# A change to a kernel

A Trainium2 kernel in raw Bass. Each change is traced through the code before it is run; then its result is given, and at the end why.

## The inputs

From the reference program:

~~~python
kernel_name = 'mk_xattn_ffn_d1_seqx_r8_ce7f29'
~~~

The reference program's inputs, by name, type and shape:

~~~text
x: float32 [8, 256, 128]
ctx_1024: float32 [8, 256, 128]
L0_xattn_Wq: float32 [128, 128]
L0_xattn_Wk: float32 [128, 128]
L0_xattn_Wv: float32 [128, 128]
L0_xattn_Wo: float32 [128, 128]
L0_xattn_bq: float32 [128]
L0_xattn_bk: float32 [128]
L0_xattn_bv: float32 [128]
L0_xattn_bo: float32 [128]
L0_ffn_shared_up: float32 [2, 64, 128]
L0_ffn_shared_down: float32 [2, 128, 64]
L0_ffn_routed_up: float32 [16, 64, 128]
L0_ffn_routed_down: float32 [16, 128, 64]
L0_ffn_router_w: float32 [16, 128]
~~~

## The kernel

This version passes the check below. Parts that the changes do not touch are left out, as marked.

~~~python
from contextlib import ExitStack
import numpy as np
import concourse.bass as bass
from concourse import mybir
F32 = mybir.dt.float32
F32R = mybir.dt.float32r
BF16 = mybir.dt.bfloat16
U32 = mybir.dt.uint32
ALU = mybir.AluOpType
ACT = mybir.ActivationFunctionType
AX = mybir.AxisListType.X
P = 128
BANK = 512
class Turn:
    def __init__(self, at, first, batches):
        self.at, self.first, self.batches = at, first, batches
    def batch(self, lag):
        c = self.at - lag
        return None if isinstance(c, int) and not 0 <= c < self.batches else c
    def side(self, lag):
        return (self.first - lag) % 2
def count(n):
    return max(n, 0) if isinstance(n, int) else n
def xattn_moe_kernel(nc, x, ctx_t, wq_t, wk_t, wv_t, wo_t, bq, bk, bv, bo, sup_t, rup_t, sdown, rdown, router_t,
                     ident, ident_bf, future, spread, expert_no, head_rows, out):
    NB, S, E = x.shape
    T = NB * S
    H, DH = 16, 8
    QB = S // P
    G, J = 4, 4
    UNITS = 12
    NR, TOPK = router_t.shape[1], 4
    NCH = (sup_t.shape[1] + rup_t.shape[1]) // P
    NTT = T // P
    NCT = T // BANK
    PAIRS = ((0, 3), (0, 4), (0, 5), (1, 3), (1, 4), (2, 3))
    MROWS, MROW0 = 2, 96
    VW = 32
    VSTEP = VW // DH
    LAST_LAG = 4
    X_PARTS = ((0, 2), (2, 4), (4, 8), (8, 12), (12, 16))
    QK_TICK = 1
    x_v = x.rearrange("b (t p) e -> p (b t) e", p=P)
    out_v = out.rearrange("b (t p) e -> p (b t) e", p=P)
    with ExitStack() as stack:
        def sb(name, shape, dt):
            return stack.enter_context(nc.sbuf_tensor("sb_" + name, shape, dt))
        def sem(name):
            return stack.enter_context(nc.semaphore("s_" + name))
        psum = stack.enter_context(nc.psum_tensor("psum", [P, 8, BANK], F32))
        BANK_M, MB, BANK_S, SB, BANK_PV, BANK_A, BANK_B = 0, 3, 3, 2, 5, 6, 7
        id_f = sb("id_f", [P, P], F32)
# ... lines 53 to 75 left out
        x2 = sb("x2", [P, NTT, E], F32)
# ... lines 77 to 121 left out
        UP_BANKS, NF = 3, 4
        DOWN_LAG = 3
        gel = [probs[2 * (n // 3)][:, BANK * (n % 3):BANK * (n % 3) + BANK] for n in range(NF + 1)]
        hid = [probs[2 * (n // 3) + 1][:, BANK * (n % 3):BANK * (n % 3) + BANK] for n in range(NF + 1)]
        buf = [k % NF for k in range(NCH - 1)] + [NF]
        hid_h = [sb(f"hid_h{n}", [P, BANK], F32R) for n in range(NF + 1)]
        hid_l = [sb(f"hid_l{n}", [P, BANK], F32R) for n in range(NF + 1)]
        y_t = o_raw[:, 0:2, :].rearrange("p g q -> p (g q)")
        y = o_raw[:, 2:4, :].rearrange("p g (a e) -> p (g a) e", e=E)
        x_in = [sem(f"x_in{q}") for q in range(len(X_PARTS))]
        id_in, w_in, c_in, ff_in = sem("id_in"), sem("w_in"), sem("c_in"), sem("ff_in")
        mask_in = sem("mask_in")
        zero_set, half_set, ones_set, ones_in, v_ones_set = (sem("zero_set"), sem("half_set"), sem("ones_set"),
# ... lines 135 to 139 left out
        pads_set = sem("pads_set")
        w_hi, w_lo, spr_set = sem("w_hi"), sem("w_lo"), sem("spr_set")
        ctx_in = [sem(f"ctx_in{s}") for s in range(2)]
        qk_ps, qk_hi, qk_less = sem("qk_ps"), sem("qk_hi"), sem("qk_less")
        qk_mid, qk_lo = sem("qk_mid"), sem("qk_lo")
        op_in = [sem(f"op_in{h}") for h in range(2)]
        v_ps, v_read = sem("v_ps"), sem("v_read")
        m_ps, m_max = sem("m_ps"), sem("m_max")
        m_split, mt_ps, mt_read = sem("m_split"), sem("mt_ps"), sem("mt_read")
        m_in = [sem(f"m_in{h}") for h in range(2)]
        s_ps, s_exp, s_mask = sem("s_ps"), sem("s_exp"), sem("s_mask")
        pv_ps, pv_read = sem("pv_ps"), sem("pv_read")
        num_in, den_in, rden_in = sem("num_in"), sem("den_in"), sem("rden_in")
        den_inv, rden_ps, att_done, o_ps, x2_done = sem("den_inv"), sem("rden_ps"), sem("att_done"), sem("o_ps"), sem("x2_done")
        stats2, rstd2, xn2_done = sem("stats2"), sem("rstd2"), sem("xn2_done")
        xn2t_ps, xn2t_read, xh_done, xl_done = sem("xn2t_ps"), sem("xn2t_read"), sem("xh_done"), sem("xl_done")
        r_ps, r_exp, r_step = sem("r_ps"), sem("r_exp"), sem("r_step")
        g_step, g_last = sem("g_step"), sem("g_last")
        gt_ps, gt_read = sem("gt_ps"), sem("gt_read")
        u_ps, gate_ps, u_gelu, hid_done = sem("u_ps"), sem("gate_ps"), sem("u_gelu"), sem("hid_done")
        hid_hi, hid_lo, d_ps, d_read, y_ps, y_done = (sem("hid_hi"), sem("hid_lo"), sem("d_ps"), sem("d_read"),
                                                      sem("y_ps"), sem("y_done"))
        out_done, unused = sem("out_done"), sem("unused")
        RSTEPS = 11
        block = stack.enter_context(nc.Block())
        def attention(turn_of):
            for i in range(NB + LAST_LAG):
                turn_of(Turn(i, i, NB))
        early_units = ((8, 9, 10), (0, 1, 2, 3, 4, 6, 8, 9, 10), tuple(range(UNITS)))
        early = {at: m for m, at in enumerate([(NB + 1 + i, t) for i, units in enumerate(early_units) for t in units])}
        def early_chunk(turn, t):
            m = early.get((turn.at, t)) if isinstance(turn.at, int) else None
            return None if m is None else divmod(m, NCH)
        def late(turn, t):
            return t + 2 if turn.at >= NB + 2 else t
        def last_scores(turn):
            return isinstance(turn.at, int) and turn.at == NB + 1
        def exp_units(turn, t):
            return [n for n in (2 * t, 2 * t + 1) if n < UNITS] if last_scores(turn) else [t]
        def sums(turn, t):
            c2, c3 = turn.batch(2), turn.batch(3)
            if last_scores(turn):
                steps = {1: [(c3, 3)], 3: [(c2, 0)], 4: [(c2, 1)], 6: [(c2, 2)], 7: [(c2, 3)]}
            elif isinstance(turn.at, int) and turn.at > NB + 1:
                steps = {}
            else:
                steps = {1: [(c3, 3)], 5: [(c2, 0)], 8: [(c2, 1)], 11: [(c2, 2)]}
            return [(c, g) for c, g in steps.get(t, []) if c is not None]
        def sums_read(turn, t):
            c2, c3 = turn.batch(2), turn.batch(3)
            if last_scores(turn):
                steps = {1: [(c3, 1)], 5: [(c2, 0)], 8: [(c2, 1)]}
            elif isinstance(turn.at, int) and turn.at > NB + 1:
                steps = {}
            else:
                steps = {1: [(c3, 1)], 9: [(c2, 0)]}
            return [(c, n) for c, n in steps.get(t, []) if c is not None]
        def pairs(queue, side, half, *which):
            heads = slice(half * H // 2, (half + 1) * H // 2)
            rows = slice(half * P // 2, (half + 1) * P // 2)
            for n in which:
                a, b = PAIRS[n]
                row = n // 2 + 64 * (n % 2)
                queue.dma_start(qk_op[side][row:row + 32:4, heads, :, :], qk2[side][rows, a:b + 1:b - a, :])\
                    .then_inc(op_in[half], 16)
        def weight_piece(turn, t, unit):
            at = UNITS * (turn.at - 3) + t - 3
            if not 0 <= at < 2 * UNITS or at % 3 != unit:
                return None
            w = NCH * P // 4
            return at // UNITS, slice(w * (at % UNITS // 3), w * (at % UNITS // 3) + w)
        def projection(turn, t, unit):
            if isinstance(turn.at, int) and turn.at < 2:
                return {(0, unit): Turn(0, 0, NB), (0, UNITS - 1): Turn(1, 1, NB)}.get((turn.at, t))
            return turn if t == unit and turn.batch(0) is not None else None
# ... lines 215 to 221 left out
        def bank_free(turn, bank, step):
            order = users[bank]
            at = [u[0] for u in order].index(step)
            for back in range(1, 3 * len(order)):
                name, lag, reader, per, which = order[(at - back) % len(order)]
                c = Turn(turn.at - (0 if back <= at else 1 + (back - at - 1) // len(order)), 0, NB).batch(lag)
                if c is not None:
                    return reader, count(per * c + which)
            return None
        @block.sync
        def _(sp):
            def load_x(q):
                tiles = slice(*X_PARTS[q])
                sp.dma_start(x2[:, tiles, :], x_v[:, tiles, :]).then_inc(x_in[q], 16)
            def load_ctx(c):
                sp.wait_ge(v_ps, count(c - 2))
                sp.dma_start(ctx3[c % 3][:, :], ctx_t[:, c * S:(c + 1) * S]).then_inc(ctx_in[c % 2], 16)
            load_x(0)
            sp.dma_start(id_f[:, :], ident).then_inc(id_in, 16)
            def operands(c, side, half):
                if c < 2:
                    sp.wait_ge(zeros_set[side], 2)
                if c == 1:
                    sp.wait_ge(m_ps, 1)
                sp.wait_ge(s_ps, count(UNITS * (c - 2) + UNITS // 2 * (half + 1)))
                sp.wait_ge(qk_hi, 2 * c + 2)
                pairs(sp, side, half, 0)
                sp.wait_ge(qk_mid, c + 1)
                pairs(sp, side, half, 1, 3, 4)
                sp.wait_ge(qk_lo, c + 1)
                pairs(sp, side, half, 2, 5)
            def maxima(c, side, half):
                heads = slice(half * H // 2, (half + 1) * H // 2)
                sp.wait_ge(mt_read, count(2 * c + 1 + half))
                sp.dma_start(q_op[side][MROW0:MROW0 + MROWS, heads, :], m_t[half][:, :]).then_inc(m_in[half], 16)
            def turn_of(turn):
# ... lines 258 to 288 left out
                if c is not None:
                    sp.wait_ge(den_inv, count(c + 1))
                    sp.wait_ge(rden_ps, count(c))
                    sp.dma_start(rden_h[0:H, :], rden[:, :]).then_inc(rden_in, 16)
                c = turn.batch(0)
                if c is not None:
                    operands(c, turn.side(0), 0)
                c = turn.batch(1)
                if c is not None:
                    maxima(c, turn.side(1), 0)
                if turn.at == 2:
                    for dst, src in ((up_f[:, 0:P], sup_t), (up_f[:, P:NCH * P], rup_t), (dn_f[:, 0:E], sdown),
                                     (dn_f[:, E:NCH * E].rearrange("p (c h) -> p c h", h=E), rdown), (spr_b[:, :, :], spread)):
                        sp.dma_start(dst, src).then_inc(ff_in, 16)
            attention(turn_of)
            with sp.Fori(0, NCT) as n:
                sp.wait_ge(y_done, n + 2)
                sp.dma_start(out_v[:, bass.ds(n * (BANK // P), BANK // P), :], y).then_inc(out_done, 16)
            sp.wait_ge(out_done, 16 * (NCT + 1))
        @block.gpsimd
        def _(pool):
            nc.gpsimd.memset(zero[:, :], 0.0).then_inc(zero_set, 1)
            nc.gpsimd.memset(halfs[:, :], -0.5).then_inc(half_set, 1)
            def rstd_1(q):
                tiles = slice(*X_PARTS[q])
                pool.wait_ge(stats1, 2 * tiles.stop)
                nc.gpsimd.tensor_scalar(var1[:, tiles], mv1[:, tiles, 1], 1e-5, None, ALU.add).then_inc(rstd1, 1)
                pool.wait_ge(rstd1, 2 * q + 1)
                nc.gpsimd.tensor_tensor(rs1[:, tiles], var1[:, tiles], halfs[:, tiles], ALU.pow).then_inc(rstd1, 1)
            def lo_part(dst, full, high, n=slice(None)):
                return nc.gpsimd.tensor_tensor(dst[:, n], full[:, n], high[:, n].bitcast(F32), ALU.subtract)
            def select(c, t):
                g, u = divmod(t, 3)
                pool.wait_ge(s_exp, count(UNITS * c + t + 1))
                if u < 2:
                    v = probs[g][:, u * BANK:(u + 1) * BANK].rearrange("p (j q) -> p j q", j=2)[:, :, 0:P]
                else:
                    v = probs[g][:, J * S:J * S + J * P].rearrange("p (j q) -> p j q", j=J)
                nc.gpsimd.affine_select(out=v, in_=v, compare_op=ALU.is_ge, fill=0.0, base=0,
                                        pattern=[[0, v.shape[1]], [1, P]], channel_multiplier=-1).then_inc(s_mask, 1)
            def add_bo(q):
                tiles = slice(4 * q, 4 * q + 4)
                pool.wait_ge(xn_done, 4 * q + 4)
                pool.wait_ge(bo_done, 1)
                nc.gpsimd.tensor_tensor(x2[:, tiles, :], x2[:, tiles, :],
                                        bo_sb[:, :].unsqueeze(1).to_broadcast([P, 4, E]), ALU.add).then_inc(resid, 1)
            def project(turn):
                c = turn.batch(0)
                qk = qk2[turn.side(0)]
                pool.wait_ge(qk_mid, count(c + 1))
                nc.gpsimd.tensor_tensor(qk[:, 2:6:3, :], qk_res[:, :, :], qk[:, 1:5:3, :], ALU.subtract).then_inc(qk_lo, 1)
            def split_gates(c):
                pool.wait_ge(r_step, RSTEPS * (c + 1))
                nc.gpsimd.tensor_copy(g_parts[:, :, 0, :], gate[:, :, :]).then_inc(g_step, 1)
                pool.wait_ge(g_step, c + 1)
                nc.gpsimd.tensor_tensor(g_parts[:, :, 1, :], gate[:, :, :], g_parts[:, :, 0, :].bitcast(F32), ALU.subtract)\
                    .then_inc(g_last, 1)
            def turn_of(turn):
                for t in range(UNITS):
                    c = turn.batch(4)
                    if t == 0 and c is not None:
                        pool.wait_ge(stats2, count(4 * c + 4))
                        nc.gpsimd.tensor_scalar(var2[:, :], mv2[:, :, 1], 1e-5, None, ALU.add).then_inc(rstd2, 1)
                        pool.wait_ge(rstd2, count(2 * c + 1))
                        nc.gpsimd.tensor_tensor(rs2[:, :], var2[:, :], halfs[:, 0:QB], ALU.pow).then_inc(rstd2, 1)
# ... lines 354 to 362 left out
                    if piece is not None:
                        which, cols = piece
                        pool.wait_ge(w_hi, 4 * which + cols.stop // (NCH * P // 4))
                        lo_part((up_l, dn_l)[which], (up_f, dn_f)[which], (up_h, dn_h)[which], cols).then_inc(w_lo, 1)
                    if (turn.at, t) in ((2, 2), (2, 5), (2, 8), (3, 8)):
                        add_bo(((2, 2), (2, 5), (2, 8), (3, 8)).index((turn.at, t)))
# ... lines 369 to 376 left out
                    if t == late(turn, 6) and c is not None:
                        pool.wait_ge(xh_done, count(c + 1))
                        nc.gpsimd.tensor_tensor(xl[:, bass.ds(c * S, S)], xn2_t[:, :],
                                                xh[:, bass.ds(c * S, S)].bitcast(F32), ALU.subtract).then_inc(xl_done, 1)
                if not isinstance(turn.at, int):
                    return
# ... lines 383 to 405 left out
        def _(act):
# ... lines 407 to 414 left out
            def gelu(n, k):
                at = n * NCH + k
                act.wait_ge(u_ps, at + 1)
                act.wait_ge(hid_done, count(at - NF + 1))
                nc.scalar.activation(gel[buf[k]], psum[:, k % UP_BANKS, :], ACT.Gelu).then_inc(u_gelu, 1)
            def high(n, k):
                at = n * NCH + k
                act.wait_ge(hid_done, at + 1)
                act.wait_ge(d_ps, count(at - NF + 1))
                nc.scalar.copy(hid_h[buf[k]][:, :], hid[buf[k]]).then_inc(hid_hi, 1)
            def read_d(n):
                act.wait_ge(d_ps, (n + 1) * NCH)
                act.wait_ge(y_ps, n + 1)
                nc.scalar.copy(y_t, psum[:, 5, :]).then_inc(d_read, 1)
            def chunk(n, k, first):
                gelu(n, k)
                if k > 0:
                    high(n, k - 1)
                elif not first:
                    high(n - 1, NCH - 1)
                if k == DOWN_LAG - 1 and not first:
                    read_d(n - 1)
            def read_gates(c):
                act.wait_ge(gt_ps, c + 1)
                nc.scalar.copy(gate_t[:, c * S:(c + 1) * S], psum[:, BANK_A, 0:S]).then_inc(gt_read, 1)
            def read_xn(q):
                act.wait_ge(xnt_ps, q + 1)
                a, b = X_PARTS[q]
                nc.scalar.copy(xn_t[:, P * a:P * b], psum[:, xn_bank[q], 0:P * (b - a)]).then_inc(xnt_read, 1)
            def read_pv(c, n):
                act.wait_ge(pv_ps, count(G * c + 2 * n + 2))
                act.wait_ge(num_in, count(16 * c))
                act.wait_ge(den_in, count(16 * c))
                nc.scalar.copy(o_raw[:, 2 * n:2 * n + 2, :].rearrange("p g q -> p (g q)"), psum[:, BANK_PV, :])\
                    .then_inc(pv_read, 1)
            def read_maxima(c, half):
                act.wait_ge(mt_ps, count(2 * c + 1 + half))
                act.wait_ge(m_in[half], count(16 * c))
                nc.scalar.copy(m_t[half][:, :], psum[0:MROWS * H // 2, BANK_B, 0:S // 2].bitcast(BF16)).then_inc(mt_read, 1)
            def project(turn):
                c = turn.batch(0)
                act.wait_ge(qk_ps, count(c + 1))
                for half in range(2):
                    act.wait_ge(op_in[half], count(96 * (c - 1)))
                if isinstance(c, int) and c == 0:
                    act.wait_ge(w_in, 64)
                for n, bias in enumerate((bq_sb, bk_sb)):
                    nc.scalar.activation(qk2[turn.side(0)][:, 3 * n, :], psum[:, BANK_A, S * n:S * n + S], ACT.Identity,
                                         bias=bias[:, :]).then_inc(qk_hi, 1)
            def turn_of(turn):
                for t in range(UNITS):
                    c = turn.batch(2)
                    for n in exp_units(turn, t) if c is not None else []:
                        g, u = divmod(n, 3)
                        act.wait_ge(s_ps, count(UNITS * c + n + 1))
                        nc.scalar.activation(probs[g][:, u * BANK:(u + 1) * BANK], psum[:, BANK_S + n % SB, :], ACT.Exp,
                                             scale=float(DH) ** -0.5).then_inc(s_exp, 1)
# ... lines 472 to 474 left out
                    if piece is not None:
                        which, cols = piece
                        act.wait_ge(ff_in, 16 * 5)
                        nc.scalar.copy((up_h, dn_h)[which][:, cols], (up_f, dn_f)[which][:, cols]).then_inc(w_hi, 1)
                    if turn.at == 5 and t in (2, 4, 7, 9):
                        if t == 2:
                            act.wait_ge(pads_set, 3)
                        cols = slice(2 * (2, 4, 7, 9).index(t), 2 * (2, 4, 7, 9).index(t) + 2)
                        nc.scalar.copy(spr[0:2 * NR, P * cols.start:P * cols.stop],
                                       spr_b[0:2 * NR, cols, :].rearrange("p c e -> p (c e)")).then_inc(spr_set, 1)
                    for c, n in sums_read(turn, t):
                        read_pv(c, n)
# ... lines 487 to 490 left out
                    if t == late(turn, 3) and c is not None:
                        act.wait_ge(xn2t_ps, count(c + 1))
                        nc.scalar.copy(xn2_t[:, :], psum[:, BANK_B, 0:S]).then_inc(xn2t_read, 1)
                        nc.scalar.copy(xh[:, bass.ds(c * S, S)], psum[:, BANK_B, 0:S]).then_inc(xh_done, 1)
                    c = turn.batch(1)
                    if t == 7 and c is not None:
                        read_maxima(c, 0)
                    c = turn.batch(4)
                    if t == late(turn, 7) and c is not None:
                        act.wait_ge(r_step, count(RSTEPS * c + 5))
                        nc.scalar.activation(ex[:, :, :], lgm[:, :, :], ACT.Exp).then_inc(r_exp, 1)
                    c = turn.batch(1)
                    if t == 10 and c is not None:
                        act.wait_ge(v_ps, count(c + 1))
                        act.wait_ge(pv_ps, count(G * (c - 1)))
                        if isinstance(c, int) and c < 2:
                            act.wait_ge(v_ones_set, 2)
                        nc.scalar.copy(v_op[turn.side(1)][:, :, :, 0:VW:VSTEP],
                                       psum[:, BANK_A, 0:QB * P].rearrange("p (a h d) -> p a h d", a=QB, h=H)).then_inc(v_read, 1)
                    c = turn.batch(4)
                    if t == 11 and c is not None and turn.at < NB + 2:
                        read_gates(c)
                    if (turn.at, t) == (NB + 3, 2):
                        read_gates(NB - 2)
                    if isinstance(turn.at, int) and (turn.at, t) in xn_units:
                        read_xn(xn_units[turn.at, t])
                    if (turn.at, t) == (0, 9):
                        act.wait_ge(zeros_set[0], 2)
                        act.wait_ge(qk_hi, 2)
                        pairs(act, 0, 1, 0)
                    at = early_chunk(turn, t)
                    if at == (1, 0):
                        act.wait_ge(num_in, 16 * NB)
                        act.wait_ge(den_in, 16 * NB)
                    if at is not None:
                        chunk(*at, at[0] == 0)
                if turn.at == 0:
                    act.wait_ge(qk_mid, 1)
                    pairs(act, 0, 1, 1, 3, 4)
                    act.wait_ge(qk_lo, 1)
                    pairs(act, 0, 1, 2, 5)
            read_xn(0)
            attention(turn_of)
            for m in range(len(early), NCT * NCH):
                chunk(*divmod(m, NCH), False)
                if divmod(m, NCH) == (NCT - 2, NCH - 2):
                    read_gates(NB - 1)
            high(NCT - 1, NCH - 1)
            read_d(NCT - 1)
        @block.vector
        def _(dve):
            def gated(n, k):
                at = n * NCH + k
                dve.wait_ge(u_gelu, at + 1)
                dve.wait_ge(hid_lo, count(at - NF + 1))
                if k == 0:
                    nc.vector.tensor_copy(hid[buf[k]], gel[buf[k]]).then_inc(hid_done, 1)
                else:
                    dve.wait_ge(gate_ps, (NCH - 1) * n + k)
                    nc.vector.tensor_tensor(hid[buf[k]], gel[buf[k]], psum[:, 3 + k % 2, :], ALU.mult)\
                        .then_inc(hid_done, 1)
            def low(n, k):
                at = n * NCH + k
                dve.wait_ge(hid_hi, at + 1)
                dve.wait_ge(d_ps, count(at - NF + 1))
                nc.vector.tensor_tensor(hid_l[buf[k]][:, :], hid[buf[k]], hid_h[buf[k]][:, :].bitcast(F32),
                                        ALU.subtract).then_inc(hid_lo, 1)
            def finish(n):
                dve.wait_ge(y_ps, n + 2)
                dve.wait_ge(out_done, 16 * (n + 1))
                nc.vector.tensor_tensor(y, psum[:, BANK_B, :].rearrange("p (a e) -> p a e", e=E),
                                        x2[:, bass.ds(n * (BANK // P), BANK // P), :], ALU.add).then_inc(y_done, 1)
            def chunk(n, k, first):
                gated(n, k)
                if k > 0:
                    low(n, k - 1)
                elif not first:
                    low(n - 1, NCH - 1)
                if (n, k) == (2, 0):
                    finish(0)
                if k == DOWN_LAG + 1 and n > 1:
                    finish(n - 1)
            def stats_1(q):
                tiles = range(*X_PARTS[q])
                dve.wait_ge(x_in[q], 16)
                for a in tiles:
                    nc.vector.bn_stats(st1[:, a, :], x2[:, a, :]).then_inc(stats1, 1)
                for n, a in enumerate(tiles):
                    dve.wait_ge(stats1, 2 * tiles[0] + n + 1)
                    nc.vector.bn_aggr(mv1[:, a, :], st1[:, a, :]).then_inc(stats1, 1)
                dve.wait_ge(stats1, 2 * tiles[-1] + 2)
            def apply_1(q):
                dve.wait_ge(rstd1, 2 * q + 2)
                for a in range(*X_PARTS[q]):
                    nc.vector.tensor_scalar(xn[:, a, :], x2[:, a, :], mv1[:, a, 0:1], rs1[:, a:a + 1],
                                            ALU.subtract, ALU.mult).then_inc(xn_done, 1)
            def split_maxima(c, side, half):
                heads = slice(half * H // 2, (half + 1) * H // 2)
                m = mx[side][:, :, heads]
                high, low = (m_parts[half][:, :, n, :] for n in range(2))
                if c == 0:
                    dve.wait_ge(pads_set, 2)
                dve.wait_ge(m_max, count(UNITS * c + UNITS // 2 * (half + 1)))
                dve.wait_ge(mt_ps, count(2 * c - 1 + half))
                nc.vector.tensor_scalar(high, m, -1.0, None, ALU.mult).then_inc(m_split, 1)
                dve.wait_ge(m_split, count(4 * c + 2 * half + 1))
                nc.vector.scalar_tensor_tensor(low, m, -1.0, high, ALU.mult, ALU.subtract).then_inc(m_split, 1)
            def choose(c, t):
                def after(n):
                    dve.wait_ge(r_step, count(RSTEPS * c + n))
# ... lines 601 to 615 left out
                if t == 8:
                    after(6)
                    nc.vector.tensor_reduce(chosen[:, :, :], is_top[:, :, :, :], AX, ALU.add).then_inc(r_step, 1)
                    dve.wait_ge(r_exp, count(c + 1))
                    nc.vector.tensor_reduce(exs[:, :], ex[:, :, :], AX, ALU.add).then_inc(r_step, 1)
                if t == 9:
                    after(8)
# ... lines 623 to 627 left out
            def project(turn):
                c = turn.batch(0)
                qk = qk2[turn.side(0)]
                dve.wait_ge(qk_lo, count(c))
                dve.wait_ge(qk_hi, count(2 * c + 2))
                for n, bias in enumerate((bq_sb, bk_sb)):
                    nc.vector.scalar_tensor_tensor(qk_res[:, n, :], psum[:, BANK_A, S * n:S * n + S], bias[:, :],
                                                   qk[:, 3 * n, :], ALU.add, ALU.subtract).then_inc(qk_less, 1)
                dve.wait_ge(qk_less, count(2 * c + 2))
                nc.vector.tensor_copy(qk[:, 1:5:3, :], qk_res[:, :, :]).then_inc(qk_mid, 1)
            def turn_of(turn):
                for t in range(UNITS):
                    c = turn.batch(1)
                    if c is not None:
                        g, u = divmod(t, 3)
                        dve.wait_ge(m_ps, count(UNITS * c + t + 1))
                        if u < 2:
                            src = psum[:, BANK_M + t % MB, :].rearrange("p (j k) -> p j k", j=2)
                            dst = mx[turn.side(1)][:, 1, J * g + 2 * u:J * g + 2 * u + 2]
                        else:
                            src = psum[:, BANK_M + t % MB, :].rearrange("p (j k) -> p j k", j=J)
                            dst = mx[turn.side(1)][:, 0, J * g:J * g + J]
                        nc.vector.tensor_reduce(dst, src, AX, ALU.max).then_inc(m_max, 1)
                        if t in (5, 11):
                            split_maxima(c, turn.side(1), t // 6)
# ... lines 653 to 675 left out
                    if t == 9 and c is not None:
                        dve.wait_ge(rden_ps, count(c + 1))
                        dve.wait_ge(num_in, count(16 * (c + 1)))
                        dve.wait_ge(o_ps, count(c))
                        nc.vector.tensor_tensor(att[:, :], psum[:, BANK_B, 0:S], num[:, :], ALU.mult).then_inc(att_done, 1)
                    c = turn.batch(3)
                    if t == 11 and c is not None:
                        dve.wait_ge(o_ps, count(c + 1))
                        dve.wait_ge(resid, c // 2 + 1)
                        rows = x2[:, bass.ds(c * QB, QB), :]
                        nc.vector.tensor_tensor(rows, psum[:, BANK_B, 0:QB * P].rearrange("p (a e) -> p a e", a=QB), rows,
                                                ALU.add).then_inc(x2_done, 1)
                        dve.wait_ge(x2_done, count(c + 1))
                        dve.wait_ge(rstd2, count(2 * c))
                        for a in range(QB):
                            nc.vector.bn_stats(st2[:, a, :], x2[:, bass.ds(c * QB + a, 1), :].rearrange("p a e -> p (a e)"))\
                                .then_inc(stats2, 1)
                        for a in range(QB):
# ... lines 694 to 701 left out
                        chunk(*at, at[0] == 0)
                if turn.at == 0:
                    stats_1(3)
                if turn.at == 1:
                    dve.wait_ge(bv_ps, 1)
                    nc.vector.tensor_tensor(bo_sb[:, :], bo_sb[:, :], psum[:, BANK_S, 0:E], ALU.add).then_inc(bo_done, 1)
            for side in range(2):
                nc.vector.memset(v_op[side][:, :, :, :], 1.0).then_inc(v_ones_set, 1)
            for q in range(2):
                stats_1(q)
                apply_1(q)
            attention(turn_of)
            for m in range(len(early), NCT * NCH):
                chunk(*divmod(m, NCH), False)
            low(NCT - 1, NCH - 1)
            finish(NCT - 1)
        @block.tensor
        def _(pe):
            mm = nc.tensor.matmul
            def wait_bank(turn, bank, step):
                got = bank_free(turn, bank, step)
                if got is not None:
                    pe.wait_ge(*got)
            def up(n, k):
                at = n * NCH + k
                cols = bass.ds(n * BANK, BANK)
                w = slice(P * k, P * k + P)
                pe.wait_ge(u_gelu, count(at - UP_BANKS + 1))
                mm(psum[:, k % UP_BANKS, :], up_h[:, w], xh[:, cols], start=True, stop=False)
                mm(psum[:, k % UP_BANKS, :], up_h[:, w], xl[:, cols], start=False, stop=False)
                mm(psum[:, k % UP_BANKS, :], up_l[:, w], xh[:, cols], start=False, stop=True).then_inc(u_ps, 1)
                if k > 0:
                    pe.wait_ge(hid_done, count(at - 1) if isinstance(at, int) else at - 1)
                    mm(psum[:, 3 + k % 2, :], spr[:, P * (k - 1):P * k], gate_t[:, cols], start=True, stop=True).then_inc(gate_ps, 1)
            def down(n, k):
                at = n * NCH + k
                w = slice(E * k, E * k + E)
                if k == 0:
                    pe.wait_ge(d_read, n)
                pe.wait_ge(hid_hi, at + 1)
                mm(psum[:, 5, :], dn_h[:, w], hid_h[buf[k]][:, :], start=(k == 0), stop=False)
                mm(psum[:, 5, :], dn_l[:, w], hid_h[buf[k]][:, :], start=False, stop=False)
                pe.wait_ge(hid_lo, at + 1)
                mm(psum[:, 5, :], dn_h[:, w], hid_l[buf[k]][:, :], start=False, stop=(k == NCH - 1)).then_inc(d_ps, 1)
            def transpose_y(n):
                pe.wait_ge(d_read, n + 1)
                pe.wait_ge(y_done, n + 1)
                for a in range(BANK // P):
                    last = nc.tensor.transpose(psum[:, BANK_B, P * a:P * a + P], y_t[:, P * a:P * a + P], id_f[:, :])
                last.then_inc(y_ps, 1)
            def chunk(n, k, first):
                up(n, k)
                if k >= DOWN_LAG:
                    down(n, k - DOWN_LAG)
                elif not first:
                    down(n - 1, NCH - DOWN_LAG + k)
                if n > 0 and k == (NCH - 1 if n == 1 else DOWN_LAG):
                    transpose_y(n - 1)
            def transpose_xn(q):
                a, b = X_PARTS[q]
                pe.wait_ge(xn_done, b)
                if q == 2:
                    pe.wait_ge(xnt_read, q - 1)
                if q > 2:
                    pe.wait_ge(mt_read, 2 * (q - 2))
                for n in range(b - a):
                    last = nc.tensor.transpose(psum[:, xn_bank[q], P * n:P * n + P], xn[:, a + n, :], id_f[:, :])
                last.then_inc(xnt_ps, 1)
            def max_unit(c, side, t):
                g, u = divmod(t, 3)
                if t % 6 == 0:
                    pe.wait_ge(op_in[t // 6], count(96 * (c + 1)))
                pe.wait_ge(m_max, count(UNITS * c + t - MB + 1))
                bank = psum[:, BANK_M + t % MB, :]
                if u < 2:
# ... lines 777 to 780 left out
                    for n, h in enumerate(heads):
                        last = mm(v[:, n, :], q_op[side][0:MROW0, h, P:2 * P], k_op[side][0:MROW0, h, :], start=False,
                                  stop=(n == 1), skip_group_check=True)
                else:
# ... lines 785 to 787 left out
                    for n in range(J):
                        last = mm(v[:, n, :], q_op[side][0:MROW0, J * g + n, 0:P], k_op[side][0:MROW0, J * g + n, 0:P],
                                  start=False, stop=(n == J - 1), skip_group_check=True)
                last.then_inc(m_ps, 1)
            def exp_unit(c, side, t):
                g, u = divmod(t, 3)
                if t % 6 == 0:
                    pe.wait_ge(m_in[t // 6], count(16 * (c + 1)))
                pe.wait_ge(s_exp, count(UNITS * c + t - SB + 1))
                if (c, t) == (0, 0):
                    pe.wait_ge(bo_done, 1)
                bank = psum[:, BANK_S + t % SB, :]
                if u < 2:
                    for n in range(2):
                        h = J * g + 2 * u + n
                        last = mm(bank[:, S * n:S * n + S], k_op[side][:, h, 0:P], q_op[side][:, h, :], start=True, stop=True)
                else:
                    for n in range(J):
                        h = J * g + n
                        last = mm(bank[:, P * n:P * n + P], k_op[side][:, h, P:2 * P], q_op[side][:, h, P:2 * P],
                                  start=True, stop=True)
                last.then_inc(s_ps, 1)
            def pv(c, side, g):
                pe.wait_ge(s_mask, count(UNITS * c + 3 * g + 3))
                if g == 0:
                    pe.wait_ge(v_read, count(c + 1))
                if g % 2 == 0:
                    pe.wait_ge(pv_read, count(2 * c + g // 2))
                col = S * (g % 2)
                bank = psum[:, BANK_PV, :]
                for j in range(J):
                    mm(bank[32 * j:32 * j + 32, col:col + S], v_op[side][:, 0, J * g + j, :],
                       probs[g][:, S * j:S * j + S], start=True, stop=False)
                for j in range(J):
                    last = mm(bank[32 * j:32 * j + 32, col + P:col + S], v_op[side][:, 1, J * g + j, :],
                              probs[g][:, J * S + P * j:J * S + P * j + P], start=False, stop=True)
                last.then_inc(pv_ps, 1)
            def transpose_maxima(turn, c, half):
                pe.wait_ge(m_split, count(4 * c + 2 * half + 2))
                if half == 0 and turn.at in (2, 3):
                    pe.wait_ge(xnt_read, turn.at + 2)
                wait_bank(turn, BANK_B, f"max{half}")
                bank = psum[:, BANK_B, :].bitcast(BF16)
                for a in range(QB):
                    last = nc.tensor.transpose(bank[:, P * a:P * a + P],
                                               m_parts[half][:, a, :, :].rearrange("p m h -> p (m h)"), id_b[:, :])
                last.then_inc(mt_ps, 1)
            def transpose_gates(turn, c):
                pe.wait_ge(g_last, c + 1)
                wait_bank(turn, BANK_A, "gates")
                for a in range(QB):
                    last = nc.tensor.transpose(psum[:, BANK_A, P * a:P * a + P],
                                               g_parts[:, a, :, :].rearrange("p n r -> p (n r)").bitcast(F32), id_f[:, :])
                last.then_inc(gt_ps, 1)
            def project(turn):
                c = turn.batch(0)
                pe.wait_ge(ctx_in[c % 2], 16 * (c // 2 + 1))
                wait_bank(turn, BANK_A, "qk")
                mm(psum[:, BANK_A, S:2 * S], wk_sb[:, :], ctx3[c % 3][:, :], start=True, stop=True)
                if isinstance(c, int):
                    pe.wait_ge(xnt_read, c + 1 if c < 2 else c // 2 + 2)
                mm(psum[:, BANK_A, 0:S], wq_sb[:, :], xn_t[:, bass.ds(c * S, S)], start=True, stop=True).then_inc(qk_ps, 1)
            def turn_of(turn):
                for t in range(UNITS):
                    c = turn.batch(1)
                    if c is not None:
                        max_unit(c, turn.side(1), t)
                    c = turn.batch(2)
                    if c is not None:
                        for n in exp_units(turn, t):
                            exp_unit(c, turn.side(2), n)
                        if t == 0:
                            transpose_maxima(turn, c, 1)
                    for c, g in sums(turn, t):
                        pv(c, turn.side(3 if g == 3 and not (last_scores(turn) and t > 1) else 2), g)
                    p = projection(turn, t, QK_TICK)
                    if p is not None:
                        project(p)
                    c = turn.batch(4)
                    if t == late(turn, 3) and c is not None:
                        pe.wait_ge(xn2_done, count(QB * (c + 1)))
                        wait_bank(turn, BANK_B, "xn2")
                        for a in range(QB):
                            last = nc.tensor.transpose(psum[:, BANK_B, P * a:P * a + P], xn2[:, a, :], id_f[:, :])
                        last.then_inc(xn2t_ps, 1)
                    if t == late(turn, 5) and c is not None:
                        pe.wait_ge(xn2t_read, count(c + 1))
                        wait_bank(turn, BANK_A, "router")
                        for a in range(QB):
                            last = mm(psum[:, BANK_A, NR * a:NR * a + NR], xn2_t[:, P * a:P * a + P], rw_sb[:, :],
                                      start=True, stop=True)
                        last.then_inc(r_ps, 1)
                    c = turn.batch(1)
                    if t == 7 and c is not None:
                        transpose_maxima(turn, c, 0)
                    if t == 9 and c is not None:
# ... lines 884 to 886 left out
                        for a in range(QB):
                            last = mm(psum[:, BANK_A, P * a:P * a + P], ctx3[c % 3][:, P * a:P * a + P], wv_sb[:, :],
                                      start=True, stop=True)
                        last.then_inc(v_ps, 1)
                    c = turn.batch(3)
                    if t == 9 and c is not None:
                        pe.wait_ge(rden_in, count(16 * (c + 1)))
                        wait_bank(turn, BANK_B, "rden")
                        mm(psum[:, BANK_B, 0:S], hrow[:, :], rden_h[:, :], start=True, stop=True).then_inc(rden_ps, 1)
                    if t == 11 and c is not None:
                        pe.wait_ge(att_done, count(c + 1))
                        wait_bank(turn, BANK_B, "o")
                        for a in range(QB):
                            last = mm(psum[:, BANK_B, P * a:P * a + P], att[:, P * a:P * a + P], wo_sb[:, :],
                                      start=True, stop=True)
                        last.then_inc(o_ps, 1)
                    c = turn.batch(4)
                    if t == 11 and c is not None and turn.at < NB + 2:
                        transpose_gates(turn, c)
                    if (turn.at, t) == (NB + 3, 2):
                        transpose_gates(Turn(NB + 2, NB + 2, NB), NB - 2)
                    if isinstance(turn.at, int) and (turn.at, t) in xn_units:
                        transpose_xn(xn_units[turn.at, t])
                    at = early_chunk(turn, t)
                    if at == (0, 0):
                        pe.wait_ge(w_lo, 8)
                        pe.wait_ge(spr_set, 4)
                        pe.wait_ge(ff_in, 16 * 5)
                        pe.wait_ge(xl_done, BANK // S)
                        pe.wait_ge(gt_read, BANK // S + 1)
                        pe.wait_ge(m_max, UNITS * NB)
                        pe.wait_ge(s_exp, UNITS * NB)
                    if at == (0, 1):
                        pe.wait_ge(pv_read, 2 * NB)
                    if at == (1, NCH - 1):
                        pe.wait_ge(xh_done, NB)
                    if at == (2, 0):
                        pe.wait_ge(xl_done, 3 * BANK // S)
                        pe.wait_ge(gt_read, 3 * BANK // S + 1)
                    if at == (1, 0):
                        pe.wait_ge(xl_done, 2 * BANK // S)
                        pe.wait_ge(gt_read, 2 * BANK // S + 1)
                    if at is not None:
                        chunk(*at, at[0] == 0)
                if not isinstance(turn.at, int):
                    return
                if turn.at == 0:
                    pe.wait_ge(mask_in, 32)
                if turn.at == 1:
# ... lines 936 to 938 left out
                    pe.wait_ge(xnt_read, 3)
            pe.sem_inc(y_ps, 1)
            pe.sem_inc(y_done, 1)
            pe.sem_inc(out_done, 16)
            pe.wait_ge(id_in, 16)
            transpose_xn(0)
            pe.wait_ge(w_in, 64)
            attention(turn_of)
            for m in range(len(early), NCT * NCH):
                if divmod(m, NCH) == (NCT - 1, 0):
                    pe.wait_ge(xl_done, NB)
                    pe.wait_ge(gt_read, NB + 1)
                chunk(*divmod(m, NCH), False)
                if divmod(m, NCH) == (NCT - 2, NCH - 2):
                    transpose_gates(Turn(NB + 3, NB + 3, NB), NB - 1)
            for k in range(NCH - DOWN_LAG, NCH):
                down(NCT - 1, k)
            transpose_y(NCT - 1)
def kernel(x, ctx_1024, L0_xattn_Wq, L0_xattn_Wk, L0_xattn_Wv, L0_xattn_Wo, L0_xattn_bq, L0_xattn_bk, L0_xattn_bv,
           L0_xattn_bo, L0_ffn_shared_up, L0_ffn_shared_down, L0_ffn_routed_up, L0_ffn_routed_down, L0_ffn_router_w):
    import concourse.bacc as bacc
    import ml_dtypes
    from concourse.bass_utils import run_bass_kernel_spmd
    nb, s, e = x.shape
    heads, dh = 16, 8
    n = np.arange(e).reshape(2, heads // 2, dh).transpose(0, 2, 1).reshape(-1)
    r = np.arange(e).reshape(4, 4, dh).transpose(1, 2, 0).reshape(-1)
    n_routed, ed, _ = L0_ffn_routed_up.shape
    n_shared = L0_ffn_shared_up.shape[0]
    pairs = n_routed // 2
    spread = np.zeros((3, n_routed, pairs, 128), np.float32)
    for c in range(pairs):
        for half in range(2):
            spread[:, 2 * c + half, c, ed * half:ed * half + ed] = 1.0
    head_rows = np.zeros((heads, 4, dh, 4), np.float32)
    for h in range(heads):
        head_rows[h, h // 4, :, h % 4] = 1.0
    future = np.where(np.arange(128)[None, :] > np.arange(128)[:, None], -1e30, 0.0)
    arrays = {
        "x": x,
        "ctx_t": np.asarray(ctx_1024).reshape(nb * s, e).T,
        "wq_t": np.asarray(L0_xattn_Wq)[n].T,
        "wk_t": np.asarray(L0_xattn_Wk)[n].T,
        "wv_t": np.asarray(L0_xattn_Wv).T,
        "wo_t": np.asarray(L0_xattn_Wo)[:, r].T,
        "bq": np.asarray(L0_xattn_bq)[n][:, None],
        "bk": np.asarray(L0_xattn_bk)[n][:, None],
        "bv": np.asarray(L0_xattn_bv)[r][:, None],
        "bo": L0_xattn_bo,
        "sup_t": np.asarray(L0_ffn_shared_up).reshape(n_shared * ed, e).T,
        "rup_t": np.asarray(L0_ffn_routed_up).reshape(n_routed * ed, e).T,
        "sdown": np.asarray(L0_ffn_shared_down).transpose(0, 2, 1).reshape(n_shared * ed, e),
        "rdown": np.asarray(L0_ffn_routed_down).transpose(0, 2, 1).reshape(pairs, 128, e).transpose(1, 0, 2),
        "router_t": np.asarray(L0_ffn_router_w).T,
        "ident": np.eye(128, dtype=np.float32),
        "ident_bf": np.eye(128).astype(ml_dtypes.bfloat16),
        "future": future.astype(ml_dtypes.bfloat16),
        "spread": spread.reshape(3 * n_routed, pairs, 128).astype(ml_dtypes.bfloat16),
        "expert_no": np.arange(n_routed, dtype=np.float32),
        "head_rows": head_rows.reshape(heads, e),
    }
    nc = bacc.Bacc("TRN2", target_bir_lowering=False, num_devices=1)
    given, args = {}, []
    for name, a in arrays.items():
        a = np.ascontiguousarray(a)
        given[f"in_{name}"] = a
        args.append(nc.dram_tensor(f"in_{name}", a.shape, mybir.dt.from_np(a.dtype), kind="ExternalInput").ap())
    args.append(nc.dram_tensor("out_0", (nb, s, e), mybir.dt.float32, kind="ExternalOutput").ap())
    xattn_moe_kernel(nc, *args)
    got = run_bass_kernel_spmd(nc, [given], core_ids=[0])
    return got.results[0]["out_0"]
~~~

## The check

Each version is built for the chip and then run in the instruction-level simulator with its race detector on. The run must end, and the outputs must be finite and agree with the reference within bounds. A version can fail by a data race, a semaphore race, a deadlock, NaN or inf, wrong values, a read of memory that it has not written, or a refusal by the build. The simulator fills memory that was never written with NaN and refuses most reads of bytes that still belong to an earlier tile. The race detector takes semaphore waits and drains, with what follows from them, as order. Queue order serves between TensorE's matmuls and transposes, except in the row-tile case below; on another engine it does not order a compute instruction's write after an earlier compute instruction's read, whatever the distance. It also counts as data races, when nothing orders them, two engines on one PSUM bank and 32-partition quadrant, reads included; two matmuls from different row tiles of one tiling mode into one bank and quadrant; and two Pool instructions in which different Q7 cores both read or both write the same 16 partitions, the cores being counted from each operand's start partition. A wait on an engine's compute instruction covers its earlier compute instructions. Most reads of SBUF or PSUM bytes last written under another tensor's name are refused, padding included.

## Change 1, to the kernel above

~~~diff
--- before.py
+++ after.py
@@ -160,6 +160,7 @@
         hid_hi, hid_lo, d_ps, d_read, y_ps, y_done = (sem("hid_hi"), sem("hid_lo"), sem("d_ps"), sem("d_read"),
                                                       sem("y_ps"), sem("y_done"))
         out_done, unused = sem("out_done"), sem("unused")
+        d_half, y_half, y_sum = ([sem(f"{name}{h}") for h in range(2)] for name in ("d_half", "y_half", "y_sum"))
         RSTEPS = 11
         block = stack.enter_context(nc.Block())
         def attention(turn_of):
@@ -301,10 +302,12 @@
                                      (dn_f[:, E:NCH * E].rearrange("p (c h) -> p c h", h=E), rdown), (spr_b[:, :, :], spread)):
                         sp.dma_start(dst, src).then_inc(ff_in, 16)
             attention(turn_of)
-            with sp.Fori(0, NCT) as n:
+            for n in range(NCT - 1):
                 sp.wait_ge(y_done, n + 2)
-                sp.dma_start(out_v[:, bass.ds(n * (BANK // P), BANK // P), :], y).then_inc(out_done, 16)
-            sp.wait_ge(out_done, 16 * (NCT + 1))
+                sp.dma_start(out_v[:, n * (BANK // P):(n + 1) * (BANK // P), :], y).then_inc(out_done, 16)
+            sp.wait_ge(y_sum[0], 1)
+            sp.dma_start(out_v[:, NTT - 4:NTT - 2, :], y[:, 0:2, :]).then_inc(out_done, 16)
+            sp.wait_ge(out_done, 16 * (NCT + 2))
         @block.gpsimd
         def _(pool):
             nc.gpsimd.memset(zero[:, :], 0.0).then_inc(zero_set, 1)
@@ -510,7 +513,7 @@
                     c = turn.batch(4)
                     if t == 11 and c is not None and turn.at < NB + 2:
                         read_gates(c)
-                    if (turn.at, t) == (NB + 3, 2):
+                    if (turn.at, t) == (NB + 3, 6):
                         read_gates(NB - 2)
                     if isinstance(turn.at, int) and (turn.at, t) in xn_units:
                         read_xn(xn_units[turn.at, t])
@@ -536,7 +539,11 @@
                 if divmod(m, NCH) == (NCT - 2, NCH - 2):
                     read_gates(NB - 1)
             high(NCT - 1, NCH - 1)
-            read_d(NCT - 1)
+            act.wait_ge(d_ps, NCT * NCH)
+            act.wait_ge(y_ps, NCT)
+            nc.scalar.copy(y_t[:, 0:S], psum[:, 5, 0:S]).then_inc(d_half[0], 1)
+            act.wait_ge(y_sum[1], 1)
+            act.dma_start(out_v[:, NTT - 2:NTT, :], y[:, 2:4, :]).then_inc(out_done, 16)
         @block.vector
         def _(dve):
             def gated(n, k):
@@ -714,7 +721,15 @@
             for m in range(len(early), NCT * NCH):
                 chunk(*divmod(m, NCH), False)
             low(NCT - 1, NCH - 1)
-            finish(NCT - 1)
+            dve.wait_ge(d_ps, NCT * NCH)
+            dve.wait_ge(y_ps, NCT)
+            nc.vector.tensor_copy(y_t[:, S:2 * S], psum[:, 5, S:2 * S]).then_inc(d_half[1], 1)
+            dve.wait_ge(out_done, 16 * NCT)
+            for h in range(2):
+                dve.wait_ge(y_half[h], 1)
+                nc.vector.tensor_tensor(y[:, 2 * h:2 * h + 2, :],
+                                        psum[:, BANK_B, S * h:S * h + S].rearrange("p (a e) -> p a e", e=E),
+                                        x2[:, NTT - 4 + 2 * h:NTT - 2 + 2 * h, :], ALU.add).then_inc(y_sum[h], 1)
         @block.tensor
         def _(pe):
             mm = nc.tensor.matmul
@@ -726,10 +741,17 @@
                 at = n * NCH + k
                 cols = bass.ds(n * BANK, BANK)
                 w = slice(P * k, P * k + P)
+                if at == 0:
+                    pe.wait_ge(w_lo, 8)
+                    pe.wait_ge(xl_done, BANK // S)
+                    pe.wait_ge(m_max, UNITS * NB)
                 pe.wait_ge(u_gelu, count(at - UP_BANKS + 1))
                 mm(psum[:, k % UP_BANKS, :], up_h[:, w], xh[:, cols], start=True, stop=False)
                 mm(psum[:, k % UP_BANKS, :], up_h[:, w], xl[:, cols], start=False, stop=False)
                 mm(psum[:, k % UP_BANKS, :], up_l[:, w], xh[:, cols], start=False, stop=True).then_inc(u_ps, 1)
+            def spread_gates(n, k):
+                at = n * NCH + k
+                cols = bass.ds(n * BANK, BANK)
                 if k > 0:
                     pe.wait_ge(hid_done, count(at - 1) if isinstance(at, int) else at - 1)
                     mm(psum[:, 3 + k % 2, :], spr[:, P * (k - 1):P * k], gate_t[:, cols], start=True, stop=True).then_inc(gate_ps, 1)
@@ -750,7 +772,9 @@
                     last = nc.tensor.transpose(psum[:, BANK_B, P * a:P * a + P], y_t[:, P * a:P * a + P], id_f[:, :])
                 last.then_inc(y_ps, 1)
             def chunk(n, k, first):
-                up(n, k)
+                if n > 0 or k > 1:
+                    up(n, k)
+                spread_gates(n, k)
                 if k >= DOWN_LAG:
                     down(n, k - DOWN_LAG)
                 elif not first:
@@ -858,6 +882,8 @@
                             exp_unit(c, turn.side(2), n)
                         if t == 0:
                             transpose_maxima(turn, c, 1)
+                    if (turn.at, t) in ((NB + 1, 2), (NB + 1, 5)):
+                        up(0, t // 3)
                     for c, g in sums(turn, t):
                         pv(c, turn.side(3 if g == 3 and not (last_scores(turn) and t > 1) else 2), g)
                     p = projection(turn, t, QK_TICK)
@@ -903,18 +929,14 @@
                     c = turn.batch(4)
                     if t == 11 and c is not None and turn.at < NB + 2:
                         transpose_gates(turn, c)
-                    if (turn.at, t) == (NB + 3, 2):
+                    if (turn.at, t) == (NB + 3, 6):
                         transpose_gates(Turn(NB + 2, NB + 2, NB), NB - 2)
                     if isinstance(turn.at, int) and (turn.at, t) in xn_units:
                         transpose_xn(xn_units[turn.at, t])
                     at = early_chunk(turn, t)
                     if at == (0, 0):
-                        pe.wait_ge(w_lo, 8)
                         pe.wait_ge(spr_set, 4)
-                        pe.wait_ge(ff_in, 16 * 5)
-                        pe.wait_ge(xl_done, BANK // S)
                         pe.wait_ge(gt_read, BANK // S + 1)
-                        pe.wait_ge(m_max, UNITS * NB)
                         pe.wait_ge(s_exp, UNITS * NB)
                     if at == (0, 1):
                         pe.wait_ge(pv_read, 2 * NB)
@@ -953,7 +975,12 @@
                     transpose_gates(Turn(NB + 3, NB + 3, NB), NB - 1)
             for k in range(NCH - DOWN_LAG, NCH):
                 down(NCT - 1, k)
-            transpose_y(NCT - 1)
+            pe.wait_ge(y_done, NCT)
+            for h in range(2):
+                pe.wait_ge(d_half[h], 1)
+                for a in (2 * h, 2 * h + 1):
+                    last = nc.tensor.transpose(psum[:, BANK_B, P * a:P * a + P], y_t[:, P * a:P * a + P], id_f[:, :])
+                last.then_inc(y_half[h], 1)
 def kernel(x, ctx_1024, L0_xattn_Wq, L0_xattn_Wk, L0_xattn_Wv, L0_xattn_Wo, L0_xattn_bq, L0_xattn_bk, L0_xattn_bv,
            L0_xattn_bo, L0_ffn_shared_up, L0_ffn_shared_down, L0_ffn_routed_up, L0_ffn_routed_down, L0_ffn_router_w):
     import concourse.bacc as bacc
~~~

### Trace

1. The hunks, in order.
- New semaphore pairs `d_half`, `y_half`, `y_sum`.
- SP: the output loop becomes a Python loop over `NCT - 1` blocks; half of `y` is stored after `y_sum[0]`; the final wait becomes `16 * (NCT + 2)`.
- ACT: `read_gates(NB - 2)` moves from tick 2 to tick 6 of turn NB+3.
- ACT tail: `read_d(NCT - 1)` is replaced by a copy of `psum[:, 5, 0:S]` into `y_t[:, 0:S]`, then a DMA of `y[:, 2:4, :]`.
- DVE tail: `finish(NCT - 1)` is replaced by a copy of `psum[:, 5, S:2 * S]` and two adds reading halves of `BANK_B` (bank 7).
- PE `up`: gains waits on `w_lo`, `xl_done`, `m_max` at `at == 0`; the gate matmul is split off as `spread_gates` (banks 3, 4).
- PE `chunk`: skips `up` for (0,0) and (0,1).
- PE turn NB+1: `up(0, 0)` at t=2, `up(0, 1)` at t=5 (banks 0, 1).
- PE: `transpose_gates` for NB-2 moves to tick 6; four waits leave the `at == (0, 0)` block.
- PE tail: `transpose_y(NCT - 1)` is replaced by two pairs of transposes into bank 7.

2. Numbers. `early_units` has 3 + 9 + 12 = 24 entries. `o_raw[:, 0:2, :]` flattens to one bank and `pv` uses columns of width S, so S = 256, QB = 2. `X_PARTS` ends at 16, so NTT = 16, T = 2048, NB = 8, NCT = 4. The weight pieces and the 8 `spr` column groups give NCH = 9 (one shared chunk, eight routed pairs). Early chunks are m = 0..23, up to (2,5).

3. `out_done` counts. PE seeds 16. SP stores blocks 0, 1, 2, giving 32, 48, 64. DVE waits for `16 * NCT` = 64 before writing `y`, so block 2's store has finished reading it. Two half stores bring it to 96 = 16·(4+2). The two last DMAs share the semaphore, but the only wait left is for the full 96, which needs both. The count agrees.

4. PE tail against `finish(2)`. `y_done` is seeded with 1, and finish(0), (1), (2) bring it to 4. `pe.wait_ge(y_done, NCT)` waits for 4, so the read of bank 7 by finish(2) precedes the new transposes. The writes to `y_t` wait for `y_ps >= 4`, which is the seed plus transposes 0..2, so `y_t` is free. Both close.

5. Are the two readers of bank 5 ordered in the tail? ACT runs:
`act.wait_ge(d_ps, NCT * NCH)`, `act.wait_ge(y_ps, NCT)`, `nc.scalar.copy(y_t[:, 0:S], psum[:, 5, 0:S])`.
DVE runs:
`dve.wait_ge(d_ps, NCT * NCH)`, `dve.wait_ge(y_ps, NCT)`, `nc.vector.tensor_copy(y_t[:, S:2 * S], psum[:, 5, S:2 * S])`.
Both wait for d_ps = 36 and y_ps = 4, increments made by PE. DVE's last wait on ACT is `hid_hi >= 36` in `low(3, 8)`, which covers `high(3, 8)` and ACT's earlier instructions, not the later copy. ACT's next wait on DVE is `y_sum[1]`, after its copy. The increment d_ps = 36 comes from `down(3, 8)`, which waits on `hid_hi` and `hid_lo`, both before either copy. Neither copy waits on `d_half` of the other. Both read all 128 partitions of bank 5, so they share all four quadrants. The Trainium skill, "PSUM — Partial Sum Buffer", states that a ScalarE read and a VectorE read of one bank and quadrant collide even at disjoint columns, and the check counts two engines on one bank and quadrant as a race, reads included. Nothing orders the pair, on any schedule.

6. Bank 7 in the tail. DVE's add for h=0 waits for `y_half[0]` and reads `psum[:, 7, 0:256]`. PE then waits for `d_half[1]` and writes `psum[:, 7, 256:512]` with transposes a = 2, 3. `d_half[1]` comes from DVE's copy, which precedes the add, so PE does not wait for `y_sum[0]`, and the add does not wait for `y_half[1]`. That is a PE write and a DVE read on one bank and all quadrants, unordered: a second conflict, later than step 5.

7. Early `up(0, 0)` at turn 9, t=2. It writes bank 0 after `m_max >= 96`. The last maxima batch, c = 7, runs in turn 8 on DVE, so banks 0..2 are released. `up(0, 1)` at t=5 writes bank 1 behind the same wait. `w_lo >= 8`: the pieces lie in turns 3 to 5. The dropped `ff_in` wait follows through `w_lo`, `w_hi` and `act.wait_ge(ff_in, 16 * 5)`. `xl_done >= 2` needs batches 0 and 1 at lag 4, made in turns 4 and 5, and it follows `xh_done` on Pool. No cycle is seen, since all producers lie in earlier turns.

8. Score banks. `exp_unit` in turn 9 uses banks 3 and 4, and the early `up` calls use 0 and 1, so they are disjoint. `spread_gates(0, 1)` at t=9 writes bank 4 after `s_exp >= 96`, a wait kept at `at == (0, 0)`. The order of `u_ps` increments is unchanged: (0,0), (0,1), then (0,2) at t=10. `gelu(0, 0)` still waits for `u_ps >= 1`. The `hid_done` wait stays with the gate matmul.

9. Moved gates of batch 6. In turn 11 the chunks are m = 12 + t. The wait `gt_read >= 3 * BANK // S + 1` = 7 sits at (2,0), m = 18, t = 6. Batch 6 is the seventh read, so 7 needs it. At t=6 PE issues `transpose_gates` before that wait, and ACT runs `read_gates(6)` at t=6 before its chunk (2,0), after chunk (1,8), which needs only PE work of t ≤ 5. PE's transpose needs `g_last >= 7` from Pool, which does not get harder by moving later. The `users` table and the Pool and DVE ticks for the router are left out, so the other uses of bank 6 between t=2 and t=6 cannot be fully traced. On the printed lines the router matmul of batch 7 falls at `late(turn, 5)` = 7, after t=6, so the order on bank 6 is preserved.

10. Legality. An ACT-issued DMA is a plain fp32 copy from SBUF to DRAM. The DVE adds have one PSUM input each. The shapes [128, 2, 128] agree for `y`, the bank view and `x2[:, 12:14]`, `x2[:, 14:16]`. Six more semaphores stay below the 256 on the core, of which some are reserved.

11. Weighing. The earlier changes close on printed waits, with the unseen bank-6 bookkeeping as a small open point. The first certain fault is step 5, ScalarE and VectorE reading PSUM bank 5 with no order between them. Step 6, PE writing bank 7 beside a DVE read, follows it. The forecast is a data race reported as a PSUM bank conflict.

Verdict before the run: it fails with a data race (chance of passing: 3 in 100).

### Result

The version failed with a data race.

~~~text
PsumBankConflict: PSUM bank conflict (core 0): DVE READ(psum) and the earlier Activation READ(psum) both use PSUM bank 5, partitions 0-31, and nothing orders them: the earlier instruction is Activation instruction #289 and engine DVE is only synchronized with Activation instructions through #288.
Prior Instruction I-1412 : ACT TensorCopy wait:S[s_y_ps]>=4 out=[dt.float32@sb_o_raw_set:[[1024, 128], [1, 256]]] in=[dt.float32@psum_set+2560:[[4096, 128], [1, 256]]]  update:S[s_d_half0]++1
Current Instruction I-2395 : DVE TensorCopy wait:S[s_y_ps]>=4 out=[dt.float32@sb_o_raw_set+256:[[1024, 128], [1, 256]]] in=[dt.float32@psum_set+2816:[[4096, 128], [1, 256]]]  update:S[s_d_half1]++1
~~~

## Trying a fix

Step 5 found this: Activation #289 (I-1412) and DVE I-2395 copy halves of bank 5, both behind `y_ps` 4. DVE must wait for `d_half[0]`. Step 6's bank 7 conflict needs mending too; BANK_A for half 1 keeps the halves overlapping.

~~~diff
--- before.py
+++ after.py
@@ -724,4 +724,5 @@
             dve.wait_ge(d_ps, NCT * NCH)
             dve.wait_ge(y_ps, NCT)
+            dve.wait_ge(d_half[0], 1)
             nc.vector.tensor_copy(y_t[:, S:2 * S], psum[:, 5, S:2 * S]).then_inc(d_half[1], 1)
             dve.wait_ge(out_done, 16 * NCT)
@@ -729,5 +730,5 @@
                 dve.wait_ge(y_half[h], 1)
                 nc.vector.tensor_tensor(y[:, 2 * h:2 * h + 2, :],
-                                        psum[:, BANK_B, S * h:S * h + S].rearrange("p (a e) -> p a e", e=E),
+                                        psum[:, (BANK_B, BANK_A)[h], S * h:S * h + S].rearrange("p (a e) -> p a e", e=E),
                                         x2[:, NTT - 4 + 2 * h:NTT - 2 + 2 * h, :], ALU.add).then_inc(y_sum[h], 1)
         @block.tensor
@@ -980,5 +981,5 @@
                 pe.wait_ge(d_half[h], 1)
                 for a in (2 * h, 2 * h + 1):
-                    last = nc.tensor.transpose(psum[:, BANK_B, P * a:P * a + P], y_t[:, P * a:P * a + P], id_f[:, :])
+                    last = nc.tensor.transpose(psum[:, (BANK_B, BANK_A)[h], P * a:P * a + P], y_t[:, P * a:P * a + P], id_f[:, :])
                 last.then_inc(y_half[h], 1)
 def kernel(x, ctx_1024, L0_xattn_Wq, L0_xattn_Wk, L0_xattn_Wv, L0_xattn_Wo, L0_xattn_bq, L0_xattn_bk, L0_xattn_bv,
~~~

ACT's copy waits on no later DVE work, so the new wait closes no cycle. PE has waited for `gt_read` at `NB + 1` before chunk (3, 0), so BANK_A is released, and each DVE add follows its own `y_half`. Early `gelu(0, 0)` still follows `read_pv` at tick 8, which covers the last reads of `probs`. What remains open is the left-out bookkeeping around the moved gates and early `up`; a pass is likely. Chance of passing: 88 in 100.

The patched version passed the check.

The pass shows that the simulator finds no conflict left on these banks; the patched version was not run on a chip. The patch cures the fault: `d_half[0]` orders the two reads of bank 5, and bank 6 takes the second half's transposes. It gives up only the overlap of the two copies. The bank 7 conflict was never reported, so no run tested that hunk alone. The left-out bookkeeping raised no fault.

## Why change 1 failed

The Trainium skill, "PSUM — Partial Sum Buffer", and the check agree on the rule: two engines may not use one bank and 32-partition quadrant unordered, even for two reads at disjoint columns. Before the change `read_d` was the tail's only reader of that bank.

A chip would likely be harmed: one `d_ps` increment releases both copies, so overlap is likely, and the page reports status 1004 and wrong read data for overlapping readers (not run here).

The trace in hindsight. One reason in step 9 does not hold: `read_gates` runs once for each of the 8 batches, yet the passing kernel waits for `gt_read` at `NB + 1` = 9, so a left-out line adds one increment. If that increment comes early, as the `+ 1` in every such PE wait suggests, 7 is reached with batch 5, and the wait at (2,0) does not need batch 6. The move to tick 6 closes either way. Step 5 decided the case. Step 6 was not reported by a run, but follows from the same rule and the printed waits. Step 7 rested on left-out lines for the lag of the `xl_done` producer and for the `weight_piece` calls; step 9 rested on the left-out `users` table, as it said. The patched version keeps the early `up` calls and the gates at tick 6, so those doubts are settled for the simulator only.

To carry over. When the read-out of a PSUM bank is split into column halves across engines, list every engine that touches that bank and quadrant and find a semaphore wait, or a chain of them, between each two accesses from different engines, reads included. Disjoint columns and a shared wait on the producer do not order them; a wait between the two, one engine per bank, or one bank per half does away with the conflict.
